# Gated graph message-passing layer: edge scatter, mean, update, residual, layer norm

A Trainium2 kernel in raw Bass, and a series of changes to it. Each change is traced through the code, then its result is given.

The kernel takes edges in tiles of 128 and bodies of 8 tiles, in reversed body order: gpsimd gathers source and destination rows of `x`, the tensor, scalar and vector engines form and normalize messages, and gpsimd adds the combined rows into the DRAM `table`. Two bodies behind, node groups of 1024 rows are read from `table` and `x` from the highest rows downward, updated, gated, normalized and stored to `out` in units of 256 rows. The `redo` flag is set when a body holds a destination in a group that belongs to an earlier body; the first pass then reads only unused `table` rows, and `once_more` repeats all groups after the last scatter. Counting semaphores order every hand-over between the five engines and the DMA queues, with rings of 2, 4 or 8 slots reused under waits.

## The inputs

The reference program's inputs, by name, type and shape:

~~~text
x: float32 [50000, 128]
src: int32 [50000]
dst: int32 [50000]
edge_weight: float32 [50000]
L0_gnn_msg_w: float32 [256, 128]
L0_gnn_msg_b: float32 [128]
L0_gnn_msg_g: float32 [128]
L0_gnn_msg_beta: float32 [128]
L0_gnn_upd_w: float32 [256, 128]
L0_gnn_upd_b: float32 [128]
L0_gnn_upd_g: float32 [128]
L0_gnn_upd_beta: float32 [128]
L0_gnn_gate_w: float32 [128, 1]
L0_gnn_gate_b: float32 [1]
~~~

## The kernel

This version passes the check below.

~~~python
import numpy as np
import concourse.bass as bass
from concourse import mybir
from contextlib import ExitStack
P = 128
F32 = mybir.dt.float32
BF16 = mybir.dt.bfloat16
I32 = mybir.dt.int32
ALU = mybir.AluOpType
ACT = mybir.ActivationFunctionType
AX = mybir.AxisListType
EPS = 1e-5
COUNT_EPS = 1e-8
def build(nc, x, src, dst, edge_w, msg_w, msg_b, msg_g, msg_beta, upd_w, upd_b, upd_g, upd_beta, gate_w, gate_b, out):
    N, H = x.shape
    E = src.shape[0]
    assert H == P
    BODY = 8
    PAIRS = BODY // 2
    BODIES = -(-E // (P * BODY))
    TILES = BODIES * BODY
    BE = P * BODY
    REST = E - (BODIES - 1) * BE
    LAG = 7
    ROW = H + 1
    SPACE = P * TILES
    TROWS = SPACE + BE
    assert SPACE >= N + P and 0 < REST <= BE and BE == 1024
    LATER = 1.0 / 1024
    ZC = 16
    ZROWS = TROWS // (P * ZC)
    assert ZROWS * P * ZC == TROWS
    GT = 8
    GN = GT * P
    GROUPS = -(-N // GN)
    assert GROUPS == BODIES
    UT = 2
    UNITS = PAIRS * GROUPS
    DELAY = 2 * PAIRS
    PEELED = 5
    XRING = 8
    DEPTH = 9
    table = nc.dram_tensor("table", [TROWS, ROW], F32).ap()
    ctx = ExitStack()
    with ctx:
        def sb(name, shape, dt=F32):
            return ctx.enter_context(nc.sbuf_tensor(name, shape, dt))
        def sem(name):
            return ctx.enter_context(nc.semaphore(name))
        ident = sb("ident", [P, P])
        order = sb("order", [P, P])
        ones3 = sb("ones3", [3, P], BF16)
        zeros = sb("zeros", [P, ZROWS * ROW])
        eps_c = sb("eps_c", [P, 1])
        zero_c = sb("zero_c", [P, 1])
        spare_row = sb("spare_row", [P, 1])
        msg_raw = sb("msg_raw", [P, 2, H])
        msg_wg = sb("msg_wg", [P, 2, 2 * H])
        upd_raw = sb("upd_raw", [P, 2, H])
        upd_wg = sb("upd_wg", [P, 2, 2 * H])
        reverse = sb("reverse", [BODIES, BODIES])
        gate_w_b = sb("gate_w_b", [P, H])
        gate_b_b = sb("gate_b_b", [P, 1])
        neg_mean = sb("neg_mean", [P, 6])
        gains = sb("gains", [P, 2, H])
        betas = sb("betas", [P, 2, H])
        ones_c = sb("ones_c", [P, 1])
        bias_raw = sb("bias_raw", [1, 2, H])
        bias_m = sb("bias_m", [1, 2 * H])
        bias_u = sb("bias_u", [1, 2 * H])
        part_m = sb("part_m", [1, 3, 2 * H], BF16)
        part_u = sb("part_u", [1, 3, 2 * H], BF16)
        bias3_m = sb("bias3_m", [3, 2 * H], BF16)
        bias3_u = sb("bias3_u", [3, 2 * H], BF16)
        src_raw = sb("src_raw", [BODIES, BE], I32)
        dst_raw = sb("dst_raw", [BODIES, BE], I32)
        raw3 = sb("raw3", [BODIES, 3, BE])
        bound_t = sb("bound_t", [P, TILES])
        worst = sb("worst", [P, 2])
        redo_f = sb("redo_f", [1, 1])
        redo = sb("redo", [1, 4], I32)
        src_t = sb("src_t", [P, TILES + BODY], I32)
        dst_t = sb("dst_t", [P, TILES + BODY], I32)
        w_t = sb("w_t", [P, TILES + BODY])
        key_t = sb("key_t", [P, TILES + BODY])
        above_t = sb("above_t", [P, TILES + BODY])
        dgat_t = sb("dgat_t", [P, TILES + BODY])
        src_i = sb("src_i", [P, BODY], I32)
        dst_i = sb("dst_i", [P, BODY], I32)
        key_s = sb("key_s", [P, 2, BODY])
        above_s = sb("above_s", [P, 2, BODY])
        w_s = sb("w_s", [P, 2, BODY])
        rows = sb("rows", [P, BODY, 2, H])
        xT = sb("xT", [P, 2, 4 * P])
        same = sb("same", [P, 4, P])
        dup = sb("dup", [P, BODY])
        pick = sb("pick", [P, BODY])
        scat_i = sb("scat_i", [P, BODY], I32)
        sumsq = sb("sumsq", [P, BODY])
        std = sb("std", [P, BODY])
        rstd = sb("rstd", [P, BODY])
        junk = sb("junk", [P, 2, P])
        z = sb("z", [P, 4, P])
        em = sb("em", [P, 4, P])
        stage = sb("stage", [P, BODY, ROW])
        x_early = sb("x_early", [P, 2, GT, H])
        dot_junk = sb("dot_junk", [P, GT, H])
        dots = sb("dots", [P, 2, GT])
        gates = sb("gates", [P, GROUPS * GT])
        xg = sb("xg", [P, XRING, UT, H])
        tg = sb("tg", [P, XRING, UT, ROW])
        cnt = sb("cnt", [P, 4, 3, UT])
        mg = sb("mg", [P, 4, UT, H])
        nT = sb("nT", [P, 2, 2 * UT, P])
        hg = sb("hg", [P, 4, UT, H])
        yg = sb("yg", [P, 4, UT, H])
        og = sb("og", [P, 4, UT, H])
        nsq = sb("nsq", [P, UT, H])
        ss_u = sb("ss_u", [P, 4, UT])
        std_u = sb("std_u", [P, 4, UT])
        rstd_u = sb("rstd_u", [P, 4, UT])
        gate = sb("gate", [P, 2, GT])
        keep = sb("keep", [P, 2, GT])
        stats = sb("stats", [P, 2, UT, 6])
        mv = sb("mv", [P, 4, UT, 2])
        std_o = sb("std_o", [P, 4, UT])
        rstd_o = sb("rstd_o", [P, 4, UT])
        psum = ctx.enter_context(nc.psum_tensor("psum", [P, 8, 512], F32))
        bank = [psum[:, i, :] for i in range(8)]
        XTb, Yb, Db, Ab = bank[0:4]
        XTn, Yn = bank[4:6], bank[6:8]
        loaded_idx = sem("loaded_idx")
        loaded_w = sem("loaded_w")
        filled = sem("filled")
        setup_step = sem("setup_step")
        zeroed = sem("zeroed")
        consts = sem("consts")
        setup = sem("setup")
        parts_ready = sem("parts_ready")
        bias_placed = sem("bias_placed")
        idx_staged = sem("idx_staged")
        key_staged = sem("key_staged")
        gathered = [sem(f"gathered{u}") for u in range(BODY)]
        transposed = sem("transposed")
        xT_ready = sem("xT_ready")
        y_ready = sem("y_ready")
        squared = sem("squared")
        std_ready = sem("std_ready")
        same_made = sem("same_made")
        picked = sem("picked")
        scat_ready = sem("scat_ready")
        rstd_made = sem("rstd_made")
        z_made = sem("z_made")
        em_made = sem("em_made")
        summed = sem("summed")
        staged = sem("staged")
        scattered = sem("scattered")
        raw_f = sem("raw_f")
        turned = sem("turned")
        tabled = sem("tabled")
        redo_ready = sem("redo_ready")
        redo_summed = sem("redo_summed")
        early_loaded = [sem(f"early_loaded{i}") for i in range(2)]
        padded = sem("padded")
        dots_made = sem("dots_made")
        gates_made = sem("gates_made")
        unit_loaded = [sem(f"unit_loaded{i}") for i in range(XRING)]
        cnt_step = sem("cnt_step")
        scale_ready = sem("scale_ready")
        mean_made = sem("mean_made")
        n_transposed = sem("n_transposed")
        n_xT = sem("n_xT")
        n_y = sem("n_y")
        n_squared = sem("n_squared")
        n_std = sem("n_std")
        n_rstd = sem("n_rstd")
        n_gate = sem("n_gate")
        n_z = sem("n_z")
        n_h = sem("n_h")
        n_sum = sem("n_sum")
        n_stats = sem("n_stats")
        n_mv = sem("n_mv")
        o_std = sem("o_std")
        o_rstd = sem("o_rstd")
        o_done = sem("o_done")
        stored = [sem(f"stored{i}") for i in range(4)]
        block = ctx.enter_context(nc.Block())
        def await_next(eng, sem, count, due, by):
            if isinstance(count, int):
                eng.wait_ge(sem, count)
            else:
                eng.wait_ge(sem, due)
                eng.reg_add(due, due, by)
        def bodies(eng, body, turn=None):
            for i in range(PEELED):
                body(i, i % 2)
            with eng.Fori(0, (BODIES - PEELED) // 2) as h:
                body(2 * h + PEELED, 1)
                body(2 * h + (PEELED + 1), 0)
        def tail(turn):
            for j in range(PAIRS * BODIES - DELAY, UNITS + DEPTH):
                turn(j, j % XRING)
        def once_more(eng, unit, prepare=None, finish=None):
            eng.wait_ge(redo_ready, 4)
            flag = eng.value_load(redo[0:1, 0:1])
            with eng.If(flag > 0):
                if prepare:
                    prepare()
                with eng.Fori(0, GROUPS // 2) as h:
                    for a in range(2):
                        for k in range(PAIRS):
                            s = (PAIRS * (GROUPS + a) + k) % XRING
                            unit(2 * PAIRS * h + (UNITS + PAIRS * a + k), s, 2 * h + a)
                for k in range(PAIRS):
                    unit(2 * UNITS - PAIRS + k, (2 * UNITS - PAIRS + k) % XRING, GROUPS - 1)
                if finish:
                    finish()
        def there(n):
            return not isinstance(n, int) or 0 <= n < UNITS
        def reused(n, ring):
            return not isinstance(n, int) or n >= ring
        def filled_to(n, slot, ring, by):
            return by // ring * (n - slot) + by
        def unit_rows(a, base, kk):
            return a[bass.ds(base, GN), :].rearrange("(p c h) n -> p c (h n)", c=PAIRS, h=UT)[:, kk, :]
        @block.sync
        def _(sp):
            sp.wait_ge(padded, 2)
            for t, a in ((src_raw, src), (dst_raw, dst)):
                sp.dma_start(t[0:BODIES - 1, :], a[0:E - REST].rearrange("(b e) -> b e", e=BE)).then_inc(loaded_idx, 16)
                sp.dma_start(t[BODIES - 1:BODIES, 0:REST], a[E - REST:E].rearrange("(b e) -> b e", b=1)).then_inc(loaded_idx, 16)
            sp.wait_ge(padded, 3)
            sp.dma_start(raw3[0:BODIES - 1, 2, :], edge_w[0:E - REST].rearrange("(b e) -> b e", e=BE)).then_inc(loaded_idx, 16)
            sp.dma_start(raw3[BODIES - 1:BODIES, 2, 0:REST], edge_w[E - REST:E].rearrange("(b e) -> b e", b=1)).then_inc(loaded_idx, 16)
            sp.wait_ge(filled, 1)
            zview = table.rearrange("(p c r) n -> p c (r n)", c=ZC, r=ZROWS)
            for c in range(ZC):
                sp.dma_start(zview[:, c, :], zeros[:, :]).then_inc(zeroed, 16)
            sp.wait_ge(parts_ready, 6)
            for j in range(3):
                sp.dma_start(bias3_m[j:j + 1, :], part_m[:, j, :]).then_inc(bias_placed, 16)
                sp.dma_start(bias3_u[j:j + 1, :], part_u[:, j, :]).then_inc(bias_placed, 16)
            def base_of(m):
                if isinstance(m, int):
                    return max(N - GN * (m + 1), 0)
                return sp.snap(m * -GN + (N - GN))
            def load_early(m, a, base):
                if not isinstance(m, int) or m >= 2:
                    sp.wait_ge(dots_made, GT * (m - 1))
                sp.dma_start(x_early[:, a, :, :].rearrange("p t n -> p (t n)"),
                             x[bass.ds(base, GN), :].rearrange("(p t) n -> p (t n)", t=GT)).then_inc(early_loaded[a], 16)
            def load(n, q, table_base, base, scattered_to=None):
                if reused(n, XRING):
                    used = n - 7 if isinstance(n, int) else sp.snap(n - 7)
                if q % PAIRS == 0 and scattered_to is not None:
                    sp.wait_ge(scattered, scattered_to)
                if reused(n, XRING):
                    sp.wait_ge(n_sum, used)
                sp.dma_start(tg[:, q, :, :].rearrange("p t n -> p (t n)"), unit_rows(table, table_base, q % PAIRS)).then_inc(unit_loaded[q], 16)
                sp.dma_start(xg[:, q, :, :].rearrange("p t n -> p (t n)"), unit_rows(x, base, q % PAIRS)).then_inc(unit_loaded[q], 16)
            def last_stores(n):
                for c in range(n - 4, n):
                    sp.wait_ge(stored[c % 4], filled_to(c, c % 4, 4, 16))
            def store(n, q, last, base):
                sp.wait_ge(o_done, n + 1)
                if last and q % PAIRS == 0:
                    last_stores(n)
                sp.dma_start(unit_rows(out, base, q % PAIRS),
                             og[:, q % 4, :, :].rearrange("p t n -> p (t n)")).then_inc(stored[q % 4], 16)
            def turn(j, q, i, bases):
                if there(j):
                    if q % PAIRS == 0 and not (isinstance(j, int) and j in (0, UNITS - PAIRS)):
                        sp.reg_sub(table_row, table_row, table_step)
                    last = isinstance(j, int) and j >= UNITS - PAIRS
                    load(j, q, table_last if last else sp.snap(table_row), bases[0], 16 * BODY * (i - 1))
                if there(j - 9):
                    back = 5 if q % PAIRS == 0 else 4
                    store(j - 9, (q - 9) % XRING, isinstance(i, int) and i - back == GROUPS - 1, bases[back - 3])
            load_early(0, 0, base_of(0))
            load_early(1, 1, base_of(1))
            sp.wait_ge(redo_ready, 4)
            table_row = sp.alloc_register("table_row")
            sp.reg_mov(table_row, sp.value_load(redo[0:1, 1:2], min_val=0, max_val=SPACE))
            table_step = sp.value_load(redo[0:1, 2:3], min_val=0, max_val=GN)
            table_last = sp.value_load(redo[0:1, 3:4], min_val=0, max_val=SPACE)
            def body(i, a):
                bases = base_of(i - 2), base_of(i - 4), base_of(i - 5), base_of(i + 1)
                for k in range(PAIRS):
                    turn(PAIRS * i + (k - DELAY), (PAIRS * a + k) % XRING, i, bases)
                    if k == 0 and (not isinstance(i, int) or 1 <= i < GROUPS - 1):
                        load_early(i + 1, 1 - a, bases[3])
            for i in range(PEELED):
                body(i, i % 2)
            with sp.Fori(0, (BODIES - PEELED) // 2 - 1) as h:
                body(2 * h + PEELED, 1)
                body(2 * h + (PEELED + 1), 0)
            for i in range(BODIES - 2, BODIES):
                body(i, i % 2)
            tail(lambda j, q: turn(j, q, j // PAIRS + 2, (base_of(j // PAIRS), base_of(j // PAIRS - 2), base_of(j // PAIRS - 3))))
            last_stores(UNITS)
            def unit(n, q, m):
                if q % PAIRS == 0:
                    again[0] = base_of(m)
                load(n, q, again[0], again[0])
                store(n, q, isinstance(m, int), again[0])
            again = [None]
            once_more(sp, unit, finish=lambda: last_stores(2 * UNITS))
        @block.gpsimd
        def _(pool):
            slot_used = pool.alloc_register("slot_used")
            before = pool.alloc_register("before")
            pool.reg_mov(slot_used, BODY * PEELED - BODY + 1)
            pool.reg_mov(before, 16 * (BODY * PEELED - LAG))
            nc.gpsimd.memset(src_raw[:, :], 0).then_inc(padded, 1)
            nc.gpsimd.memset(dst_raw[:, :], N + P - 1).then_inc(padded, 1)
            nc.gpsimd.memset(raw3[:, 2, :], 0.0).then_inc(padded, 1)
            nc.gpsimd.memset(reverse[:, :], 0.0).then_inc(consts, 1)
            nc.gpsimd.memset(ident[:, :], 0.0).then_inc(consts, 1)
            nc.gpsimd.memset(order[:, :], 1.0).then_inc(consts, 1)
            pool.wait_ge(consts, 3)
            nc.gpsimd.affine_select(out=reverse[:, :], in_=reverse[:, :], compare_op=ALU.not_equal, fill=1.0,
                                    base=1 - BODIES, pattern=[[1, BODIES]], channel_multiplier=1).then_inc(consts, 1)
            nc.gpsimd.affine_select(out=ident[:, :], in_=ident[:, :], compare_op=ALU.not_equal, fill=1.0,
                                    base=0, pattern=[[-1, P]], channel_multiplier=1).then_inc(consts, 1)
            nc.gpsimd.affine_select(out=order[:, :], in_=order[:, :], compare_op=ALU.is_ge, fill=LATER,
                                    base=0, pattern=[[1, P]], channel_multiplier=-1).then_inc(consts, 1)
            nc.gpsimd.iota(spare_row[:, :], pattern=[[0, 1]], base=N, channel_multiplier=1,
                           allow_small_or_imprecise_dtypes=True).then_inc(consts, 1)
            nc.gpsimd.iota(bound_t[:, :].rearrange("p (m u) -> p m u", u=BODY), pattern=[[-GN, BODIES], [0, BODY]],
                           base=N, channel_multiplier=0, allow_small_or_imprecise_dtypes=True).then_inc(consts, 1)
            def gather(i, u):
                first = isinstance(i, int) and i == 0
                if u % 4 == 0:
                    pool.wait_ge(idx_staged, 2 * i + (u // 4 + 1))
                if not first:
                    await_next(pool, transposed, BODY * i + (u - BODY + 1), slot_used, 1)
                for j, idx in ((0, src_i), (1, dst_i)):
                    nc.gpsimd.indirect_dma_start(
                        rows[:, u, j, :], None, x, bass.IndirectOffsetOnAxis(ap=idx[:, u:u + 1], axis=0)
                    ).then_inc(gathered[u], 16)
            def scatter(i, u):
                pool.wait_ge(staged, PAIRS * i + (u // 2 + 1))
                pool.wait_ge(scat_ready, 2 * (PAIRS * i + (u // 2 + 1)))
                if isinstance(i, int) and i == 0 and u == 0:
                    pool.wait_ge(zeroed, 16 * ZC)
                else:
                    await_next(pool, scattered, 16 * (BODY * i + u), before, 16)
                nc.gpsimd.indirect_dma_start(
                    table, bass.IndirectOffsetOnAxis(ap=scat_i[:, u:u + 1], axis=0), stage[:, u, :], None,
                    compute_op=ALU.add).then_inc(scattered, 16)
            def body(i, a):
                for u in range(BODY):
                    if u >= LAG:
                        scatter(i, u - LAG)
                    elif not isinstance(i, int) or i > 0:
                        scatter(i - 1, u - LAG + BODY)
                    gather(i, u)
            bodies(pool, body)
            for u in range(BODY - LAG, BODY):
                scatter(BODIES - 1, u)
        @block.tensor
        def _(pe):
            pe.wait_ge(consts, 4)
            for c, b in ((1, XTb), (0, Yb), (2, Db)):
                if c == 2:
                    pe.wait_ge(loaded_idx, 96)
                else:
                    pe.wait_ge(raw_f, 2 - c)
                for u in range(BODY):
                    last = nc.tensor.matmul(b[:, u * BODIES:(u + 1) * BODIES], raw3[:, c, u * P:(u + 1) * P],
                                            reverse[:, :], start=True, stop=True)
                last.then_inc(turned, 1)
            pe.wait_ge(setup, 1)
            nc.tensor.matmul(Ab[0:1, 2 * P:2 * P + 1], worst[:, 1:2], ones_c[:, :], start=True, stop=True).then_inc(redo_summed, 1)
            pe.wait_ge(consts, 8)
            pe.wait_ge(bias_placed, 96)
            pe.wait_ge(tabled, 3)
            def transposes(i, k, a):
                s = PAIRS * i + k
                first = isinstance(s, int) and s == 0
                if k == 0:
                    pe.wait_ge(key_staged, i + 1)
                if not first:
                    pe.wait_ge(same_made, 2 * s)
                for h in range(2):
                    u = 2 * k + h
                    nc.tensor.transpose(Db[:, h * P:(h + 1) * P], key_s[:, a, u:u + 1].broadcast_to([P, P]), ident[:, :])
                if not first:
                    pe.wait_ge(xT_ready, s)
                for h in range(2):
                    u = 2 * k + h
                    pe.wait_ge(gathered[u], 32 * i + 32)
                    for j in range(2):
                        last = nc.tensor.transpose(XTb[:, (2 * h + j) * P:(2 * h + j + 1) * P], rows[:, u, j, :], ident[:, :])
                    last.then_inc(transposed, 1)
            def products(i, k):
                s = PAIRS * i + k
                b = k % 2
                pe.wait_ge(xT_ready, s + 1)
                if not (isinstance(s, int) and s == 0):
                    pe.wait_ge(z_made, 2 * s)
                for h in range(2):
                    o = Yb[:, h * 2 * H:(h + 1) * 2 * H]
                    nc.tensor.matmul(o, ones3[:, :], bias3_m[:, :], start=True, stop=False)
                    nc.tensor.matmul(o, xT[:, b, 2 * h * P:(2 * h + 1) * P], msg_wg[:, 0, :], start=False, stop=False)
                    last = nc.tensor.matmul(o, xT[:, b, (2 * h + 1) * P:(2 * h + 2) * P], msg_wg[:, 1, :], start=False, stop=True)
                last.then_inc(y_ready, 1)
            def sums(s, b):
                pe.wait_ge(em_made, 2 * s + 2)
                if not isinstance(s, int) or s >= 1:
                    pe.wait_ge(staged, s)
                for h in range(2):
                    q = 2 * b + h
                    last = nc.tensor.matmul(Ab[:, h * P:(h + 1) * P], same[:, q, :], em[:, q, :], start=True, stop=True)
                last.then_inc(summed, 1)
            def unit_transposes(n, q):
                pe.wait_ge(unit_loaded[q], filled_to(n, q, XRING, 32))
                pe.wait_ge(mean_made, n + 1)
                if reused(n, 2):
                    pe.wait_ge(n_xT, n - 1)
                for t in range(UT):
                    nc.tensor.transpose(XTn[q % 2][:, 2 * t * P:(2 * t + 1) * P], xg[:, q, t, :], ident[:, :])
                    last = nc.tensor.transpose(XTn[q % 2][:, (2 * t + 1) * P:(2 * t + 2) * P], mg[:, q % 4, t, :], ident[:, :])
                last.then_inc(n_transposed, 1)
            def unit_products(n, q):
                pe.wait_ge(n_xT, n + 1)
                if reused(n, 2):
                    pe.wait_ge(n_z, n - 1)
                for t in range(UT):
                    o = Yn[q % 2][:, t * 2 * H:(t + 1) * 2 * H]
                    nc.tensor.matmul(o, ones3[:, :], bias3_u[:, :], start=True, stop=False)
                    nc.tensor.matmul(o, nT[:, q % 2, 2 * t, :], upd_wg[:, 0, :], start=False, stop=False)
                    last = nc.tensor.matmul(o, nT[:, q % 2, 2 * t + 1, :], upd_wg[:, 1, :], start=False, stop=True)
                last.then_inc(n_y, 1)
            def body(i, a):
                for k in range(PAIRS):
                    n = PAIRS * i + (k - DELAY - 3)
                    q = (PAIRS * a + k - 3) % XRING
                    transposes(i, k, a)
                    if there(n):
                        unit_transposes(n, q)
                    if not (isinstance(i, int) and i == 0 and k == 0):
                        sums(PAIRS * i + (k - 1), (k - 1) % 2)
                    products(i, k)
                    if there(n):
                        unit_products(n, q)
            bodies(pe, body)
            sums(PAIRS * BODIES - 1, 1)
            def unit(n, q, m=None):
                unit_transposes(n, q)
                unit_products(n, q)
            def turn(j, q):
                if there(j - 3):
                    unit(j - 3, (q - 3) % XRING)
            tail(turn)
            once_more(pe, unit)
        @block.scalar
        def _(act):
            act.dma_start(msg_raw[:, :, :], msg_w.rearrange("(a p) n -> p a n", p=P)).then_inc(loaded_w, 16)
            act.dma_start(upd_raw[:, :, :], upd_w.rearrange("(a p) n -> p a n", p=P)).then_inc(loaded_w, 16)
            act.dma_start(gate_w_b[:, :], gate_w.rearrange("n a -> a n").broadcast_to([P, H])).then_inc(loaded_w, 16)
            for j, (g, b) in enumerate(((msg_g, msg_beta), (upd_g, upd_beta))):
                act.dma_start(gains[:, j, :], g.rearrange("(a n) -> a n", a=1).broadcast_to([P, H])).then_inc(loaded_w, 16)
                act.dma_start(betas[:, j, :], b.rearrange("(a n) -> a n", a=1).broadcast_to([P, H])).then_inc(loaded_w, 16)
            act.dma_start(bias_raw[:, 0, :], msg_b.rearrange("(a n) -> a n", a=1)).then_inc(loaded_w, 16)
            act.dma_start(bias_raw[:, 1, :], upd_b.rearrange("(a n) -> a n", a=1)).then_inc(loaded_w, 16)
            act.dma_start(gate_b_b[:, :], gate_b.rearrange("(a n) -> a n", a=1).broadcast_to([P, 1])).then_inc(loaded_w, 16)
            act.wait_ge(setup, 1)
            def evacuate(i, k):
                s = PAIRS * i + k
                act.wait_ge(transposed, 2 * s + 2)
                if not isinstance(s, int) or s >= 2:
                    act.wait_ge(y_ready, s - 1)
                nc.scalar.activation(xT[:, k % 2, :], XTb[:, :], ACT.Copy).then_inc(xT_ready, 1)
            def variances(i, k):
                s = PAIRS * i + k
                act.wait_ge(y_ready, s + 1)
                if not isinstance(s, int) or s >= 1:
                    act.wait_ge(squared, 2 * s)
                for h in range(2):
                    u = 2 * k + h
                    nc.scalar.activation(junk[:, h, :], Yb[:, h * 2 * H:h * 2 * H + H], ACT.Square,
                                         accum_out=sumsq[:, u:u + 1]).then_inc(squared, 1)
                act.wait_ge(squared, 2 * s + 2)
                nc.scalar.activation(std[:, 2 * k:2 * k + 2], sumsq[:, 2 * k:2 * k + 2], ACT.Sqrt, bias=eps_c[:, :],
                                     scale=1.0 / H).then_inc(std_ready, 1)
            def sums(s, k):
                act.wait_ge(summed, s + 1)
                if not isinstance(s, int) or s >= PAIRS:
                    act.wait_ge(scattered, 32 * s + 16 * (2 - BODY))
                nc.scalar.activation(stage[:, 2 * k:2 * k + 2, 0:H], Ab[:, 0:2 * P].rearrange("p (h n) -> p h n", h=2),
                                     ACT.Copy).then_inc(staged, 1)
            def make_gates(m, a):
                act.wait_ge(dots_made, GT * m + GT)
                nc.scalar.activation(gates[:, bass.ds(GT * m, GT)], dots[:, a, :], ACT.Sigmoid,
                                     bias=gate_b_b[:, :]).then_inc(gates_made, 1)
            def evacuate_unit(n, q):
                act.wait_ge(n_transposed, n + 1)
                if reused(n, 2):
                    act.wait_ge(n_y, n - 1)
                nc.scalar.activation(nT[:, q % 2, :, :].rearrange("p t n -> p (t n)"), XTn[q % 2][:, :], ACT.Copy).then_inc(n_xT, 1)
            def variances_unit(n, q):
                act.wait_ge(n_y, n + 1)
                if reused(n, 4):
                    act.wait_ge(n_std, n - 3)
                if reused(n, 1):
                    act.wait_ge(n_squared, UT * n)
                for t in range(UT):
                    nc.scalar.activation(nsq[:, t, :], Yn[q % 2][:, 2 * t * H:2 * t * H + H], ACT.Square,
                                         accum_out=ss_u[:, q % 4, t:t + 1]).then_inc(n_squared, 1)
                act.wait_ge(n_squared, UT * n + UT)
                if reused(n, 4):
                    act.wait_ge(n_rstd, n - 3)
                nc.scalar.activation(std_u[:, q % 4, :], ss_u[:, q % 4, :], ACT.Sqrt, scale=1.0 / H, bias=eps_c[:, :]).then_inc(n_std, 1)
            def gated(n, q, m):
                act.wait_ge(n_z, n + 1)
                act.wait_ge(n_gate, 2 * m + 2)
                for t in range(UT):
                    c = UT * (q % PAIRS) + t
                    last = nc.scalar.activation(hg[:, q % 4, t, :], hg[:, q % 4, t, :], ACT.Relu,
                                                scale=gate[:, q // PAIRS, c:c + 1])
                last.then_inc(n_h, 1)
            def std_out(n, q):
                act.wait_ge(n_mv, n + 1)
                if reused(n, 4):
                    act.wait_ge(o_rstd, n - 3)
                nc.scalar.activation(std_o[:, q % 4, :], mv[:, q % 4, :, 1], ACT.Sqrt, bias=eps_c[:, :]).then_inc(o_std, 1)
            def body(i, a):
                for k in range(PAIRS):
                    j = PAIRS * i + (k - DELAY)
                    q = PAIRS * a + k
                    evacuate(i, k)
                    if there(j - 5):
                        gated(j - 5, (q - 5) % XRING, i - 4 if k == 0 else i - 3)
                    if k == 1 and not (isinstance(i, int) and i == 0):
                        make_gates(i - 1, 1 - a)
                    if there(j - 3):
                        evacuate_unit(j - 3, (q - 3) % XRING)
                    if not (isinstance(i, int) and i == 0 and k == 0):
                        sums(PAIRS * i + (k - 1), (k - 1) % PAIRS)
                    variances(i, k)
                    if there(j - 7):
                        std_out(j - 7, (q - 7) % XRING)
                    if there(j - 3):
                        variances_unit(j - 3, (q - 3) % XRING)
            bodies(act, body)
            sums(PAIRS * BODIES - 1, PAIRS - 1)
            make_gates(GROUPS - 1, (GROUPS - 1) % 2)
            def turn(j, q):
                if there(j - 5):
                    gated(j - 5, (q - 5) % XRING, (j - 5) // PAIRS)
                if there(j - 7):
                    std_out(j - 7, (q - 7) % XRING)
                if there(j - 3):
                    evacuate_unit(j - 3, (q - 3) % XRING)
                    variances_unit(j - 3, (q - 3) % XRING)
            tail(turn)
            def unit(n, q, m):
                evacuate_unit(n, q)
                variances_unit(n, q)
                gated(n, q, m + GROUPS)
                std_out(n, q)
            once_more(act, unit)
        @block.vector
        def _(dve):
            stats_made = dve.alloc_register("stats_made")
            dve.reg_mov(stats_made, PAIRS * PEELED - DELAY - 6 + 1)
            done = [0]
            step = setup_step
            def link(ins):
                done[0] += 1
                ins.then_inc(step, 1)
                dve.wait_ge(step, done[0])
            nc.vector.memset(zeros[:, :], 0.0).then_inc(filled, 1)
            link(nc.vector.memset(ones3[:, :], 1.0))
            link(nc.vector.memset(ones_c[:, :], 1.0))
            link(nc.vector.memset(eps_c[:, :], EPS))
            dve.wait_ge(loaded_idx, 96)
            nc.vector.tensor_copy(raw3[:, 1, :], dst_raw[:, :]).then_inc(raw_f, 1)
            nc.vector.tensor_copy(raw3[:, 0, :], src_raw[:, :]).then_inc(raw_f, 1)
            dve.wait_ge(consts, 8)
            def tiles_in_order(b):
                return b[:, 0:TILES].rearrange("p (u m) -> p m u", u=BODY)
            def whole(t):
                return t[:, 0:TILES].rearrange("p (m u) -> p m u", u=BODY)
            for t in (dgat_t, src_t, key_t, w_t, above_t):
                link(nc.vector.memset(t[:, TILES:], 0))
            dve.wait_ge(turned, 1)
            nc.vector.tensor_copy(whole(key_t), tiles_in_order(XTb)).then_inc(tabled, 1)
            dve.wait_ge(tabled, 1)
            link(nc.vector.tensor_scalar(dgat_t[:, 0:TILES], key_t[:, 0:TILES], float(N - 1), None, ALU.min))
            dve.wait_ge(turned, 2)
            nc.vector.tensor_copy(whole(src_t), tiles_in_order(Yb)).then_inc(tabled, 1)
            dve.wait_ge(tabled, 2)
            def stage_idx(i, h):
                lo = BODY * i + 4 * h
                nc.vector.tensor_copy(src_i[:, 4 * h:4 * h + 4], src_t[:, bass.ds(lo, 4)])
                nc.vector.tensor_copy(dst_i[:, 4 * h:4 * h + 4], dgat_t[:, bass.ds(lo, 4)]).then_inc(idx_staged, 1)
            stage_idx(0, 0)
            stage_idx(0, 1)
            dve.wait_ge(turned, 3)
            nc.vector.tensor_copy(whole(w_t), tiles_in_order(Db)).then_inc(tabled, 1)
            link(nc.vector.tensor_scalar(above_t[:, 0:TILES], key_t[:, 0:TILES], spare_row[:, :], None, ALU.subtract))
            link(nc.vector.tensor_tensor(bound_t[:, :], dgat_t[:, 0:TILES], bound_t[:, :], ALU.subtract))
            link(nc.vector.tensor_reduce(worst[:, 0:1], bound_t[:, :], AX.X, ALU.max))
            link(nc.vector.tensor_scalar(worst[:, 1:2], worst[:, 0:1], 0.0, None, ALU.is_ge))
            dve.wait_ge(loaded_w, 16 * 10)
            for j, (raw, cen) in enumerate(((msg_raw, msg_wg), (upd_raw, upd_wg))):
                for a in range(2):
                    c = 2 * j + a
                    link(nc.vector.tensor_reduce(neg_mean[:, c:c + 1], raw[:, a, :], AX.X, ALU.add))
                    link(nc.vector.tensor_scalar(neg_mean[:, c:c + 1], neg_mean[:, c:c + 1], -1.0 / H, None, ALU.mult))
                    link(nc.vector.tensor_scalar(cen[:, a, 0:H], raw[:, a, :], neg_mean[:, c:c + 1], None, ALU.add))
                    link(nc.vector.tensor_tensor(cen[:, a, H:2 * H], cen[:, a, 0:H], gains[:, j, :], ALU.mult))
            for j, row in enumerate((bias_m, bias_u)):
                c = 4 + j
                link(nc.vector.tensor_reduce(neg_mean[0:1, c:c + 1], bias_raw[:, j, :], AX.X, ALU.add))
                link(nc.vector.tensor_scalar(neg_mean[0:1, c:c + 1], neg_mean[0:1, c:c + 1], -1.0 / H, None, ALU.mult))
                link(nc.vector.tensor_scalar(row[:, 0:H], bias_raw[:, j, :], neg_mean[0:1, c:c + 1], None, ALU.add))
                link(nc.vector.tensor_tensor(row[:, H:2 * H], row[:, 0:H], gains[0:1, j, :], ALU.mult))
            made = 0
            for row, parts in ((bias_m, part_m), (bias_u, part_u)):
                for j in range(3):
                    made = made + 1
                    nc.vector.tensor_copy(parts[:, j, :], row[:, :]).then_inc(parts_ready, 1)
                    dve.wait_ge(parts_ready, made)
                    link(nc.vector.tensor_tensor(row[:, :], row[:, :], parts[:, j, :], ALU.subtract))
            nc.vector.memset(zero_c[:, :], 0.0).then_inc(setup, 1)
            dve.wait_ge(tabled, 3)
            dve.wait_ge(redo_summed, 1)
            link(nc.vector.tensor_scalar(redo_f[:, :], Ab[0:1, 2 * P:2 * P + 1], 1.0, None, ALU.min))
            for c, (by, plus) in enumerate(((1.0, 0.0), (SPACE - (N - GN), N - GN), (-GN, GN), (SPACE, 0.0))):
                nc.vector.tensor_scalar(redo[:, c:c + 1], redo_f[:, :], float(by), float(plus), ALU.mult, ALU.add).then_inc(redo_ready, 1)
            def scale(n, q, step):
                if step == 0:
                    dve.wait_ge(unit_loaded[q], filled_to(n, q, XRING, 32))
                    if reused(n, 4):
                        dve.wait_ge(mean_made, n - 3)
                    nc.vector.tensor_scalar(cnt[:, q % 4, 0, :], tg[:, q, :, H], COUNT_EPS, None, ALU.add).then_inc(cnt_step, 1)
                elif step == 1:
                    dve.wait_ge(cnt_step, 2 * n + 1)
                    nc.vector.reciprocal(cnt[:, q % 4, 1, :], cnt[:, q % 4, 0, :]).then_inc(cnt_step, 1)
                else:
                    dve.wait_ge(cnt_step, 2 * n + 2)
                    nc.vector.scalar_tensor_tensor(cnt[:, q % 4, 2, :], tg[:, q, :, H], 0.0, cnt[:, q % 4, 1, :],
                                                   ALU.is_gt, ALU.mult).then_inc(scale_ready, 1)
            def mean(n, q):
                dve.wait_ge(scale_ready, n + 1)
                if reused(n, 4):
                    dve.wait_ge(n_transposed, n - 3)
                for t in range(UT):
                    last = nc.vector.tensor_scalar(mg[:, q % 4, t, :], tg[:, q, t, 0:H], cnt[:, q % 4, 2, t:t + 1], None, ALU.mult)
                last.then_inc(mean_made, 1)
            def group_gates(m, a, again):
                if again or not isinstance(m, int) or m >= 2:
                    dve.wait_ge(n_sum, PAIRS * (m - 1) + (UNITS if again else 0))
                if not again:
                    dve.wait_ge(gates_made, m + 1)
                these = gates[:, bass.ds(GT * m, GT)]
                nc.vector.tensor_copy(gate[:, a, :], these).then_inc(n_gate, 1)
                nc.vector.tensor_scalar(keep[:, a, :], these, -1.0, 2.0, ALU.mult, ALU.add).then_inc(n_gate, 1)
            def root_update(n, q):
                dve.wait_ge(n_std, n + 1)
                if reused(n, 4):
                    dve.wait_ge(n_z, n - 3)
                nc.vector.reciprocal(rstd_u[:, q % 4, :], std_u[:, q % 4, :]).then_inc(n_rstd, 1)
            def norm_update(n, q):
                dve.wait_ge(n_rstd, n + 1)
                if reused(n, 4):
                    dve.wait_ge(n_sum, n - 3)
                for t in range(UT):
                    last = nc.vector.scalar_tensor_tensor(
                        hg[:, q % 4, t, :], Yn[q % 2][:, (2 * t + 1) * H:(2 * t + 2) * H], rstd_u[:, q % 4, t:t + 1],
                        betas[:, 1, :], ALU.mult, ALU.add)
                last.then_inc(n_z, 1)
            def residual(n, q, m):
                dve.wait_ge(n_h, n + 1)
                dve.wait_ge(n_gate, 2 * m + 2)
                if reused(n, 4):
                    dve.wait_ge(o_done, n - 3)
                for t in range(UT):
                    c = UT * (q % PAIRS) + t
                    last = nc.vector.scalar_tensor_tensor(
                        yg[:, q % 4, t, :], xg[:, q, t, :], keep[:, q // PAIRS, c:c + 1], hg[:, q % 4, t, :], ALU.mult, ALU.add)
                last.then_inc(n_sum, 1)
            def moments(n, q):
                if reused(n, 2):
                    dve.wait_ge(n_mv, n - 1)
                dve.wait_ge(n_sum, n + 1)
                for t in range(UT):
                    last = nc.vector.bn_stats(stats[:, q % 2, t, :], yg[:, q % 4, t, :])
                last.then_inc(n_stats, 1)
            def aggregate(n, q):
                if reused(n, 4):
                    dve.wait_ge(o_done, n - 3)
                await_next(dve, n_stats, n + 1, stats_made, 1)
                for t in range(UT):
                    last = nc.vector.bn_aggr(mv[:, q % 4, t, :], stats[:, q % 2, t, :])
                last.then_inc(n_mv, 1)
            def root_out(n, q):
                dve.wait_ge(o_std, n + 1)
                if reused(n, 4):
                    dve.wait_ge(o_done, n - 3)
                nc.vector.reciprocal(rstd_o[:, q % 4, :], std_o[:, q % 4, :]).then_inc(o_rstd, 1)
            def norm_out(n, q):
                dve.wait_ge(o_rstd, n + 1)
                if reused(n, 4):
                    dve.wait_ge(stored[q % 4], filled_to(n - 4, q % 4, 4, 16))
                for t in range(UT):
                    last = nc.vector.tensor_scalar(og[:, q % 4, t, :], yg[:, q % 4, t, :], mv[:, q % 4, t, 0:1],
                                                   rstd_o[:, q % 4, t:t + 1], ALU.subtract, ALU.mult)
                last.then_inc(o_done, 1)
            def gate_dots(m, a, k):
                if k == 0:
                    dve.wait_ge(early_loaded[a], filled_to(m, a, 2, 16))
                    if not isinstance(m, int) or m >= 2:
                        dve.wait_ge(gates_made, m - 1)
                    if not isinstance(m, int) or m >= 1:
                        dve.wait_ge(dots_made, GT * m)
                for t in (2 * k, 2 * k + 1):
                    nc.vector.scalar_tensor_tensor(dot_junk[:, t, :], x_early[:, a, t, :], 1.0, gate_w_b[:, :], ALU.mult, ALU.mult,
                                                   accum_out=dots[:, a, t:t + 1]).then_inc(dots_made, 1)
            def stage_keys(i, a):
                if not isinstance(i, int) or i >= 2:
                    dve.wait_ge(em_made, BODY * (i - 1))
                    dve.wait_ge(scat_ready, BODY * (i - 1))
                lo = BODY * i
                nc.vector.tensor_copy(above_s[:, a, :], above_t[:, bass.ds(lo, BODY)])
                nc.vector.tensor_copy(w_s[:, a, :], w_t[:, bass.ds(lo, BODY)])
                nc.vector.tensor_copy(key_s[:, a, :], key_t[:, bass.ds(lo, BODY)]).then_inc(key_staged, 1)
            stage_keys(0, 0)
            def body(i, a):
                for k in range(PAIRS):
                    s = PAIRS * i + k
                    j = PAIRS * i + (k - DELAY)
                    q = PAIRS * a + k
                    b = k % 2
                    pr = slice(2 * k, 2 * k + 2)
                    if k == 0:
                        dve.wait_ge(key_staged, i + 1)
                        if not isinstance(i, int) or i >= 3:
                            group_gates(i - 3, 1 - a, False)
                    dve.wait_ge(transposed, 2 * s + 2)
                    if not isinstance(s, int) or s >= 2:
                        dve.wait_ge(summed, s - 1)
                    for h in range(2):
                        u = 2 * k + h
                        nc.vector.scalar_tensor_tensor(
                            same[:, 2 * b + h, :], Db[:, h * P:(h + 1) * P], key_s[:, a, u:u + 1], order[:, :],
                            ALU.is_equal, ALU.mult, accum_out=dup[:, u:u + 1]).then_inc(same_made, 1)
                    if k % 2 == 1:
                        stage_idx(i + 1, k // 2)
                    if k == 2:
                        stage_keys(i + 1, 1 - a)
                    if there(j - 1):
                        scale(j - 1, (q - 1) % XRING, 0)
                    if there(j - 6):
                        residual(j - 6, (q - 6) % XRING, i - 4 if k <= 1 else i - 3)
                    if there(j - 1):
                        scale(j - 1, (q - 1) % XRING, 1)
                    dve.wait_ge(same_made, 2 * s + 2)
                    nc.vector.scalar_tensor_tensor(pick[:, pr], dup[:, pr], 2.0, above_s[:, a, pr], ALU.is_lt, ALU.mult).then_inc(picked, 1)
                    if there(j - 6):
                        moments(j - 6, (q - 6) % XRING)
                    if there(j - 1):
                        scale(j - 1, (q - 1) % XRING, 2)
                    dve.wait_ge(picked, s + 1)
                    if not isinstance(i, int) or i >= 1:
                        dve.wait_ge(scattered, 32 * s + 16 * (2 - BODY))
                    nc.vector.tensor_scalar(scat_i[:, pr], pick[:, pr], spare_row[:, :], None, ALU.add).then_inc(scat_ready, 1)
                    nc.vector.tensor_scalar(stage[:, pr, H], dup[:, pr], 1 / LATER, 1 - 1 / LATER, ALU.mult, ALU.add).then_inc(scat_ready, 1)
                    if there(j - 6):
                        aggregate(j - 6, (q - 6) % XRING)
                    if there(j - 4):
                        root_update(j - 4, (q - 4) % XRING)
                    if there(j - 1):
                        mean(j - 1, (q - 1) % XRING)
                    if there(j - 4):
                        norm_update(j - 4, (q - 4) % XRING)
                    if there(j - 8):
                        root_out(j - 8, (q - 8) % XRING)
                    dve.wait_ge(std_ready, s + 1)
                    nc.vector.reciprocal(rstd[:, pr], std[:, pr]).then_inc(rstd_made, 1)
                    dve.wait_ge(rstd_made, s + 1)
                    for h in range(2):
                        u = 2 * k + h
                        nc.vector.scalar_tensor_tensor(
                            z[:, 2 * b + h, :], Yb[:, h * 2 * H + H:(h + 1) * 2 * H], rstd[:, u:u + 1], betas[:, 0, :],
                            ALU.mult, ALU.add).then_inc(z_made, 1)
                    for h in range(2):
                        u = 2 * k + h
                        dve.wait_ge(z_made, 2 * s + (h + 1))
                        nc.vector.tensor_scalar(em[:, 2 * b + h, :], z[:, 2 * b + h, :], 0.0, w_s[:, a, u:u + 1],
                                                ALU.max, ALU.mult).then_inc(em_made, 1)
                    if there(j - 8):
                        norm_out(j - 8, (q - 8) % XRING)
                    gate_dots(i, a, k)
            bodies(dve, body)
            def turn(j, q):
                if j % PAIRS == 0 and j // PAIRS - 1 < GROUPS:
                    group_gates(j // PAIRS - 1, (j // PAIRS - 1) % 2, False)
                if there(j - 4):
                    root_update(j - 4, (q - 4) % XRING)
                    norm_update(j - 4, (q - 4) % XRING)
                if there(j - 6):
                    residual(j - 6, (q - 6) % XRING, (j - 6) // PAIRS)
                    moments(j - 6, (q - 6) % XRING)
                    aggregate(j - 6, (q - 6) % XRING)
                if there(j - 1):
                    for step in range(3):
                        scale(j - 1, (q - 1) % XRING, step)
                    mean(j - 1, (q - 1) % XRING)
                if there(j - 8):
                    root_out(j - 8, (q - 8) % XRING)
                    norm_out(j - 8, (q - 8) % XRING)
            tail(turn)
            def unit(n, q, m):
                for step in range(3):
                    scale(n, q, step)
                mean(n, q)
                if q % PAIRS == 0:
                    group_gates(m, q // PAIRS, True)
                root_update(n, q)
                norm_update(n, q)
                residual(n, q, m + GROUPS)
                moments(n, q)
                aggregate(n, q)
                root_out(n, q)
                norm_out(n, q)
            once_more(dve, unit, prepare=lambda: dve.reg_mov(stats_made, UNITS + 1))
_INS = ["x", "src", "dst", "edge_weight", "L0_gnn_msg_w", "L0_gnn_msg_b", "L0_gnn_msg_g", "L0_gnn_msg_beta",
        "L0_gnn_upd_w", "L0_gnn_upd_b", "L0_gnn_upd_g", "L0_gnn_upd_beta", "L0_gnn_gate_w", "L0_gnn_gate_b"]
def kernel(**inputs):
    import numpy as _np
    import concourse.bacc as _bacc
    from concourse import mybir as _mybir
    from concourse.bass_utils import run_bass_kernel_spmd as _run
    nc = _bacc.Bacc("TRN2", target_bir_lowering=False, num_devices=1)
    arrays, args = {}, []
    for name in _INS:
        a = _np.ascontiguousarray(inputs[name])
        arrays[f"in_{name}_dram"] = a
        args.append(nc.dram_tensor(f"in_{name}_dram", a.shape, _mybir.dt.from_np(a.dtype), kind="ExternalInput").ap())
    args.append(nc.dram_tensor("out_0_dram", inputs["x"].shape, _mybir.dt.float32, kind="ExternalOutput").ap())
    build(nc, *args)
    r = _run(nc, [arrays], core_ids=[0])
    return r.results[0]["out_0_dram"]
~~~

## The check

Each version is built for the chip and then run in the instruction-level simulator with its race detector on. The run must end, and the outputs must be finite and agree with the reference within bounds. A version can fail by a data race (a PSUM bank conflict among them), a semaphore race, a deadlock, NaN or inf, wrong values, a read of memory that it has not written, or a refusal by the build. The simulator fills memory that was never written with NaN and refuses most reads of bytes that still belong to an earlier tile.

## Change 1, to the kernel above

~~~diff
--- before.py
+++ after.py
@@ -327,7 +327,7 @@
             nc.gpsimd.iota(spare_row[:, :], pattern=[[0, 1]], base=N, channel_multiplier=1,
                            allow_small_or_imprecise_dtypes=True).then_inc(consts, 1)
             nc.gpsimd.iota(bound_t[:, :].rearrange("p (m u) -> p m u", u=BODY), pattern=[[-GN, BODIES], [0, BODY]],
-                           base=N, channel_multiplier=0, allow_small_or_imprecise_dtypes=True).then_inc(consts, 1)
+                           base=0, channel_multiplier=0, allow_small_or_imprecise_dtypes=True).then_inc(consts, 1)
             def gather(i, u):
                 first = isinstance(i, int) and i == 0
                 if u % 4 == 0:
~~~

The change sets the base of the `bound_t` iota to 0 instead of `N`, so each destination is compared with `-GN` times its body number before `worst` and `redo` are derived. Two things are to be checked: whether the `redo` flag is set for every input whose first pass would be incomplete, and whether the `once_more` pass, whenever taken, rewrites all of `out` from a fully scattered `table`.

`bound_t` now holds `-GN * m` for body m, and `dgat_t` holds row indices from 0 to `N - 1`. Their difference is a destination plus 1024 m, which is at least 0. So `worst[:, 1:2]` is 1.0 in all 128 partitions, the product with `ones_c` is 128, and `ALU.min` with 1.0 makes `redo_f` 1. The flag is set for every input, those with an incomplete first pass included.

The `redo` columns become 1, `SPACE`, 0 and `SPACE`, so the first pass reads rows `SPACE` to `SPACE + 1023`. Scatters end at row N + 127, below `SPACE` by the assert. The rows read hold zeros, and `COUNT_EPS` keeps the reciprocal finite, so their mean is 0.

Before `once_more`, the sync block has waited for `scattered` at 16 * 8 * `GROUPS`, which is every scatter, and `last_stores(UNITS)` has closed the first stores. The loop takes two groups a turn, and the closing loop takes `GROUPS - 1` at row 0. Both loads use `again[0]`, and unit numbers continue from `UNITS`, so all of `out` is rewritten from a complete `table`.

Verdict: it passes the check.

Result: the version passed the check.

## Change 2, to the kernel above

This one passes the check and is taken as given; a later change starts from it.

~~~diff
--- before.py
+++ after.py
@@ -256,7 +256,7 @@
                     sp.wait_ge(scattered, scattered_to)
                 if reused(n, XRING):
                     sp.wait_ge(n_sum, used)
-                sp.dma_start(tg[:, q, :, :].rearrange("p t n -> p (t n)"), unit_rows(table, table_base, q % PAIRS)).then_inc(unit_loaded[q], 16)
+                sp.dma_start(tg[:, q, :, :].rearrange("p t n -> p (t n)"), unit_rows(table, base, q % PAIRS)).then_inc(unit_loaded[q], 16)
                 sp.dma_start(xg[:, q, :, :].rearrange("p t n -> p (t n)"), unit_rows(x, base, q % PAIRS)).then_inc(unit_loaded[q], 16)
             def last_stores(n):
                 for c in range(n - 4, n):
~~~

## Change 3, to the kernel above

~~~diff
--- before.py
+++ after.py
@@ -21,7 +21,7 @@
     TILES = BODIES * BODY
     BE = P * BODY
     REST = E - (BODIES - 1) * BE
-    LAG = 7
+    LAG = 6
     ROW = H + 1
     SPACE = P * TILES
     TROWS = SPACE + BE
@@ -225,6 +225,13 @@
             return a[bass.ds(base, GN), :].rearrange("(p c h) n -> p c (h n)", c=PAIRS, h=UT)[:, kk, :]
         @block.sync
         def _(sp):
+            zview = table.rearrange("(p c r) n -> p c (r n)", c=ZC, r=ZROWS)
+            def zero(c):
+                if c >= 2:
+                    sp.wait_ge(zeroed, 16 * (c - 1))
+                sp.dma_start(zview[:, c, :], zeros[:, :]).then_inc(zeroed, 16)
+            sp.wait_ge(filled, 1)
+            zero(0)
             sp.wait_ge(padded, 2)
             for t, a in ((src_raw, src), (dst_raw, dst)):
                 sp.dma_start(t[0:BODIES - 1, :], a[0:E - REST].rearrange("(b e) -> b e", e=BE)).then_inc(loaded_idx, 16)
@@ -232,14 +239,6 @@
             sp.wait_ge(padded, 3)
             sp.dma_start(raw3[0:BODIES - 1, 2, :], edge_w[0:E - REST].rearrange("(b e) -> b e", e=BE)).then_inc(loaded_idx, 16)
             sp.dma_start(raw3[BODIES - 1:BODIES, 2, 0:REST], edge_w[E - REST:E].rearrange("(b e) -> b e", b=1)).then_inc(loaded_idx, 16)
-            sp.wait_ge(filled, 1)
-            zview = table.rearrange("(p c r) n -> p c (r n)", c=ZC, r=ZROWS)
-            for c in range(ZC):
-                sp.dma_start(zview[:, c, :], zeros[:, :]).then_inc(zeroed, 16)
-            sp.wait_ge(parts_ready, 6)
-            for j in range(3):
-                sp.dma_start(bias3_m[j:j + 1, :], part_m[:, j, :]).then_inc(bias_placed, 16)
-                sp.dma_start(bias3_u[j:j + 1, :], part_u[:, j, :]).then_inc(bias_placed, 16)
             def base_of(m):
                 if isinstance(m, int):
                     return max(N - GN * (m + 1), 0)
@@ -277,6 +276,8 @@
                     back = 5 if q % PAIRS == 0 else 4
                     store(j - 9, (q - 9) % XRING, isinstance(i, int) and i - back == GROUPS - 1, bases[back - 3])
             load_early(0, 0, base_of(0))
+            for c in range(1, ZC):
+                zero(c)
             load_early(1, 1, base_of(1))
             sp.wait_ge(redo_ready, 4)
             table_row = sp.alloc_register("table_row")
@@ -465,6 +466,10 @@
             act.dma_start(bias_raw[:, 0, :], msg_b.rearrange("(a n) -> a n", a=1)).then_inc(loaded_w, 16)
             act.dma_start(bias_raw[:, 1, :], upd_b.rearrange("(a n) -> a n", a=1)).then_inc(loaded_w, 16)
             act.dma_start(gate_b_b[:, :], gate_b.rearrange("(a n) -> a n", a=1).broadcast_to([P, 1])).then_inc(loaded_w, 16)
+            act.wait_ge(parts_ready, 6)
+            for j in range(3):
+                act.dma_start(bias3_m[j:j + 1, :], part_m[:, j, :]).then_inc(bias_placed, 16)
+                act.dma_start(bias3_u[j:j + 1, :], part_u[:, j, :]).then_inc(bias_placed, 16)
             act.wait_ge(setup, 1)
             def evacuate(i, k):
                 s = PAIRS * i + k
~~~

The change lowers `LAG` to 6, starts the `table` zeroing earlier and issues it through a throttled `zero`, and moves the `bias3_m` and `bias3_u` copies to the scalar block. Two things are to be checked: whether each intermediate wait on `zeroed` identifies finished stores while two share that semaphore, and whether every `scatter` at the new `LAG` waits only on work reachable from gathers already issued.

`zero(0)` and `zero(1)` each add 16 to the one semaphore `zeroed`, and no wait on it stands between them. `zero(2)` then runs `sp.wait_ge(zeroed, 16 * (c - 1))`, a wait for 16 with two stores in flight. The Trainium skill's page "DMA: Bandwidth & Descriptors" states that each engine of a DMA posts its own increment and that two DMAs sharing a semaphore can fill a count together. Sixteen can therefore come from store 0, from store 1, or from parts of both, and the wait identifies no finished store. This is a semaphore race at the first throttled wait.

On a chip no data would be harmed: the chunks are disjoint, `zeros` is only read, and gpsimd's wait for `16 * ZC`, 256, is the full sum of all sixteen stores.

With `LAG` 6, `scatter` of tile t follows gathers through tile t + 5. `staged` for pair s needs tiles through 2s + 3, at most t + 3. The lag holds, so the sync block's wait on `zeroed` alone breaks the version.

Verdict: it fails with a semaphore race.

Result: the version failed with a semaphore race.

~~~text
SemaphoreRace: SP (I-65) waits for semaphore $104 zeroed >= 16, which can be met by SP (I-53) (incremented it to 16) and also by SP (I-63) (incremented it to 32): on hardware the wait may pass after either.
~~~

## Change 4, on top of change 2

~~~diff
--- before.py
+++ after.py
@@ -133,7 +133,6 @@
         loaded_w = sem("loaded_w")
         filled = sem("filled")
         setup_step = sem("setup_step")
-        zeroed = sem("zeroed")
         consts = sem("consts")
         setup = sem("setup")
         parts_ready = sem("parts_ready")
@@ -155,6 +154,7 @@
         summed = sem("summed")
         staged = sem("staged")
         scattered = sem("scattered")
+        zeroed = [sem(f"zeroed{i}") for i in range(2)]
         raw_f = sem("raw_f")
         turned = sem("turned")
         tabled = sem("tabled")
@@ -225,6 +225,13 @@
             return a[bass.ds(base, GN), :].rearrange("(p c h) n -> p c (h n)", c=PAIRS, h=UT)[:, kk, :]
         @block.sync
         def _(sp):
+            zview = table.rearrange("(p c r) n -> p c (r n)", c=ZC, r=ZROWS)
+            def zero(c):
+                if c >= 2:
+                    sp.wait_ge(zeroed[c % 2], 16 * (c // 2))
+                sp.dma_start(zview[:, c, :], zeros[:, :]).then_inc(zeroed[c % 2], 16)
+            sp.wait_ge(filled, 1)
+            zero(0)
             sp.wait_ge(padded, 2)
             for t, a in ((src_raw, src), (dst_raw, dst)):
                 sp.dma_start(t[0:BODIES - 1, :], a[0:E - REST].rearrange("(b e) -> b e", e=BE)).then_inc(loaded_idx, 16)
@@ -232,14 +239,6 @@
             sp.wait_ge(padded, 3)
             sp.dma_start(raw3[0:BODIES - 1, 2, :], edge_w[0:E - REST].rearrange("(b e) -> b e", e=BE)).then_inc(loaded_idx, 16)
             sp.dma_start(raw3[BODIES - 1:BODIES, 2, 0:REST], edge_w[E - REST:E].rearrange("(b e) -> b e", b=1)).then_inc(loaded_idx, 16)
-            sp.wait_ge(filled, 1)
-            zview = table.rearrange("(p c r) n -> p c (r n)", c=ZC, r=ZROWS)
-            for c in range(ZC):
-                sp.dma_start(zview[:, c, :], zeros[:, :]).then_inc(zeroed, 16)
-            sp.wait_ge(parts_ready, 6)
-            for j in range(3):
-                sp.dma_start(bias3_m[j:j + 1, :], part_m[:, j, :]).then_inc(bias_placed, 16)
-                sp.dma_start(bias3_u[j:j + 1, :], part_u[:, j, :]).then_inc(bias_placed, 16)
             def base_of(m):
                 if isinstance(m, int):
                     return max(N - GN * (m + 1), 0)
@@ -269,14 +268,13 @@
                              og[:, q % 4, :, :].rearrange("p t n -> p (t n)")).then_inc(stored[q % 4], 16)
             def turn(j, q, i, bases):
                 if there(j):
-                    if q % PAIRS == 0 and not (isinstance(j, int) and j in (0, UNITS - PAIRS)):
-                        sp.reg_sub(table_row, table_row, table_step)
-                    last = isinstance(j, int) and j >= UNITS - PAIRS
-                    load(j, q, table_last if last else sp.snap(table_row), bases[0], 16 * BODY * (i - 1))
+                    load(j, q, bases[0], 16 * BODY * (i - 1))
                 if there(j - 9):
                     back = 5 if q % PAIRS == 0 else 4
                     store(j - 9, (q - 9) % XRING, isinstance(i, int) and i - back == GROUPS - 1, bases[back - 3])
             load_early(0, 0, base_of(0))
+            for c in range(1, ZC):
+                zero(c)
             load_early(1, 1, base_of(1))
             sp.wait_ge(redo_ready, 4)
             table_row = sp.alloc_register("table_row")
@@ -342,7 +340,8 @@
                 pool.wait_ge(staged, PAIRS * i + (u // 2 + 1))
                 pool.wait_ge(scat_ready, 2 * (PAIRS * i + (u // 2 + 1)))
                 if isinstance(i, int) and i == 0 and u == 0:
-                    pool.wait_ge(zeroed, 16 * ZC)
+                    for z in zeroed:
+                        pool.wait_ge(z, 16 * ZC // 2)
                 else:
                     await_next(pool, scattered, 16 * (BODY * i + u), before, 16)
                 nc.gpsimd.indirect_dma_start(
@@ -465,6 +464,10 @@
             act.dma_start(bias_raw[:, 0, :], msg_b.rearrange("(a n) -> a n", a=1)).then_inc(loaded_w, 16)
             act.dma_start(bias_raw[:, 1, :], upd_b.rearrange("(a n) -> a n", a=1)).then_inc(loaded_w, 16)
             act.dma_start(gate_b_b[:, :], gate_b.rearrange("(a n) -> a n", a=1).broadcast_to([P, 1])).then_inc(loaded_w, 16)
+            act.wait_ge(parts_ready, 6)
+            for j in range(3):
+                act.dma_start(bias3_m[j:j + 1, :], part_m[:, j, :]).then_inc(bias_placed, 16)
+                act.dma_start(bias3_u[j:j + 1, :], part_u[:, j, :]).then_inc(bias_placed, 16)
             act.wait_ge(setup, 1)
             def evacuate(i, k):
                 s = PAIRS * i + k
~~~

The change zeroes `table` through two alternating `zeroed` semaphores, moves the bias copies to the scalar block, and drops the `table_row` handling from `turn`, shortening its `load` call. Two things are to be checked: whether the arguments of that `load` call bind to the parameters `load` declares, and whether the two `zeroed` waits in `scatter` cover all `ZC` stores.

`load` declares `(n, q, table_base, base, scattered_to=None)`. The call `load(j, q, bases[0], 16 * BODY * (i - 1))` binds the row to `table_base`, which this version's body ignores, binds 128 (i - 1) to `base`, and leaves `scattered_to` at `None`. The wait on `scattered` disappears, and `tg` reads `table` rows 128 (i - 1) to 128 (i - 1) + 1023.

Take `q` 4, loaded at k = 0 of an odd body i as unit 4i - 8. Vector first waits for that load in `scale` at pair 4i + 1. The `scat_ready` of pair 4i is counted earlier, so `scatter(i, 0)` knows `unit_loaded[4]` only through unit 4i - 16. The bound N - 1024 i formerly kept body i below the rows being read; it allows destinations inside the new low window. Such an add on gpsimd's queue and the read on the sync queue touch the same `table` rows with no order: a data race.

The two `zeroed` waits are 128 each, eight stores apiece, and cover all `ZC`. A second fault is that `xg` comes from the wrong rows of `x`; outputs are compared only after the run, so the race is met first.

Verdict: it fails with a data race.

Result: the version failed with a data race.

~~~text
RaceCondition: Single-core race (core 0)
WRITE(table) without proper synchronization with prior op READ(table) that updates unit_loaded4 to 496, but this WRITE only waited on unit_loaded4 >= 480. Both are SDMA packets (numbered per (queue, engine) ring, over the whole run, in the order their producers registered them): prior is packets on HWDGE queue of SP (qSPDynamicHW) engines 0,1,2,3,4,5,6,7,8,9,10,11,12,13,14,15 (#419 on engine 0); current is packet #806 on SWDGE queue 0 (qPoolDynamic) engine 0: different DMA queues, and nothing but a waited semaphore orders packets across queues. Remedy: wait the earlier DMA's semaphore before i [cut]
[cut]
~~~

## Change 5, to the kernel above

~~~diff
--- before.py
+++ after.py
@@ -133,7 +133,6 @@
         loaded_w = sem("loaded_w")
         filled = sem("filled")
         setup_step = sem("setup_step")
-        zeroed = sem("zeroed")
         consts = sem("consts")
         setup = sem("setup")
         parts_ready = sem("parts_ready")
@@ -155,6 +154,7 @@
         summed = sem("summed")
         staged = sem("staged")
         scattered = sem("scattered")
+        zeroed = [sem(f"zeroed{i}") for i in range(2)]
         raw_f = sem("raw_f")
         turned = sem("turned")
         tabled = sem("tabled")
@@ -225,6 +225,13 @@
             return a[bass.ds(base, GN), :].rearrange("(p c h) n -> p c (h n)", c=PAIRS, h=UT)[:, kk, :]
         @block.sync
         def _(sp):
+            zview = table.rearrange("(p c r) n -> p c (r n)", c=ZC, r=ZROWS)
+            def zero(c):
+                if c >= 2:
+                    sp.wait_ge(zeroed[c % 2], 16 * (c // 2))
+                sp.dma_start(zview[:, c, :], zeros[:, :]).then_inc(zeroed[c % 2], 16)
+            sp.wait_ge(filled, 1)
+            zero(0)
             sp.wait_ge(padded, 2)
             for t, a in ((src_raw, src), (dst_raw, dst)):
                 sp.dma_start(t[0:BODIES - 1, :], a[0:E - REST].rearrange("(b e) -> b e", e=BE)).then_inc(loaded_idx, 16)
@@ -232,14 +239,6 @@
             sp.wait_ge(padded, 3)
             sp.dma_start(raw3[0:BODIES - 1, 2, :], edge_w[0:E - REST].rearrange("(b e) -> b e", e=BE)).then_inc(loaded_idx, 16)
             sp.dma_start(raw3[BODIES - 1:BODIES, 2, 0:REST], edge_w[E - REST:E].rearrange("(b e) -> b e", b=1)).then_inc(loaded_idx, 16)
-            sp.wait_ge(filled, 1)
-            zview = table.rearrange("(p c r) n -> p c (r n)", c=ZC, r=ZROWS)
-            for c in range(ZC):
-                sp.dma_start(zview[:, c, :], zeros[:, :]).then_inc(zeroed, 16)
-            sp.wait_ge(parts_ready, 6)
-            for j in range(3):
-                sp.dma_start(bias3_m[j:j + 1, :], part_m[:, j, :]).then_inc(bias_placed, 16)
-                sp.dma_start(bias3_u[j:j + 1, :], part_u[:, j, :]).then_inc(bias_placed, 16)
             def base_of(m):
                 if isinstance(m, int):
                     return max(N - GN * (m + 1), 0)
@@ -277,6 +276,8 @@
                     back = 5 if q % PAIRS == 0 else 4
                     store(j - 9, (q - 9) % XRING, isinstance(i, int) and i - back == GROUPS - 1, bases[back - 3])
             load_early(0, 0, base_of(0))
+            for c in range(1, ZC):
+                zero(c)
             load_early(1, 1, base_of(1))
             sp.wait_ge(redo_ready, 4)
             table_row = sp.alloc_register("table_row")
@@ -342,7 +343,8 @@
                 pool.wait_ge(staged, PAIRS * i + (u // 2 + 1))
                 pool.wait_ge(scat_ready, 2 * (PAIRS * i + (u // 2 + 1)))
                 if isinstance(i, int) and i == 0 and u == 0:
-                    pool.wait_ge(zeroed, 16 * ZC)
+                    for z in zeroed:
+                        pool.wait_ge(z, 16 * ZC // 2)
                 else:
                     await_next(pool, scattered, 16 * (BODY * i + u), before, 16)
                 nc.gpsimd.indirect_dma_start(
@@ -465,6 +467,10 @@
             act.dma_start(bias_raw[:, 0, :], msg_b.rearrange("(a n) -> a n", a=1)).then_inc(loaded_w, 16)
             act.dma_start(bias_raw[:, 1, :], upd_b.rearrange("(a n) -> a n", a=1)).then_inc(loaded_w, 16)
             act.dma_start(gate_b_b[:, :], gate_b.rearrange("(a n) -> a n", a=1).broadcast_to([P, 1])).then_inc(loaded_w, 16)
+            act.wait_ge(parts_ready, 6)
+            for j in range(3):
+                act.dma_start(bias3_m[j:j + 1, :], part_m[:, j, :]).then_inc(bias_placed, 16)
+                act.dma_start(bias3_u[j:j + 1, :], part_u[:, j, :]).then_inc(bias_placed, 16)
             act.wait_ge(setup, 1)
             def evacuate(i, k):
                 s = PAIRS * i + k
~~~

The change starts the `table` zeroing earlier, throttled through two alternating `zeroed` semaphores, and moves the `bias3_m` and `bias3_u` copies from the sync block to the scalar block. Two things are to be checked: whether each wait on `zeroed[c % 2]` has only one possible set of finished stores behind it, and whether the scalar block's wait on `parts_ready` depends only on work already issued.

Even chunks add 16 to `zeroed[0]` and odd chunks to `zeroed[1]`. `zero(2)` waits for `zeroed[0]` at 16, which only store 0 can supply; `zero(4)` waits for 32, which needs stores 0 and 2. Before store c is issued, store c - 2 has finished, so each semaphore has at most one store in flight and each count has one meaning. gpsimd waits for `16 * ZC // 2`, 128, on both, which is eight stores each and all sixteen together. That precedes the first `scatter`, and every read of `table` is issued after a wait on `scattered`.

`parts_ready` reaches 6 through vector's setup, which needs `loaded_w` at 160, `loaded_idx` at 96, `consts` at 8 and `turned` at 3. The ten weight loads stand before the new wait in the scalar block. The index loads need only `filled` and `padded`, and the tensor engine's three turns need only `consts`, `raw_f` and `loaded_idx`. None needs a later scalar instruction.

The six copies then bring `bias_placed` to 96, where the tensor engine waits. No circle forms, and each part is written before it is copied.

Verdict: it passes the check.

Result: the version passed the check.
